# A change to a kernel

A Trainium2 kernel in raw Bass. Each change is traced through the code before it is run; then its result is given, and at the end why.

## The inputs

From the reference program:

~~~python
kernel_name = 'mk_gps_d2_gnn_r8_f89f3c'
~~~

The reference program's inputs, by name, type and shape:

~~~text
x: float32 [1250, 512]
src: int32 [21250]
dst: int32 [21250]
edge_weight: float32 [21250]
L0_gnn_Wp0: float32 [512, 512]
L0_gnn_bp0: float32 [512]
L0_gnn_Wl0: float32 [512, 512]
L0_gnn_bl0: float32 [512]
L0_gnn_Wr0: float32 [512, 512]
L0_gnn_g0: float32 [512]
L0_gnn_be0: float32 [512]
L0_gnn_Wp1: float32 [512, 512]
L0_gnn_bp1: float32 [512]
L0_gnn_Wl1: float32 [512, 512]
L0_gnn_bl1: float32 [512]
L0_gnn_Wr1: float32 [512, 512]
L0_gnn_g1: float32 [512]
L0_gnn_be1: float32 [512]
L0_gnn_Wp2: float32 [512, 512]
L0_gnn_bp2: float32 [512]
L0_gnn_Wl2: float32 [512, 512]
L0_gnn_bl2: float32 [512]
L0_gnn_Wr2: float32 [512, 512]
L0_mix_Wq: float32 [512, 512]
L0_mix_bq: float32 [512]
L0_mix_Wk: float32 [512, 512]
L0_mix_bk: float32 [512]
L0_mix_Wv: float32 [512, 512]
L0_mix_bv: float32 [512]
L0_mix_Wo: float32 [512, 512]
L0_mix_bo: float32 [512]
L0_mix_W1: float32 [512, 256]
L0_mix_b1: float32 [256]
L0_mix_W2: float32 [256, 512]
L0_mix_b2: float32 [512]
L0_mix_g1: float32 [512]
L0_mix_be1: float32 [512]
L0_mix_g2: float32 [512]
L0_mix_be2: float32 [512]
L0_ffn_Wg: float32 [512, 8]
L0_ffn_W1: float32 [8, 512, 256]
L0_ffn_b1: float32 [8, 256]
L0_ffn_W2: float32 [8, 256, 512]
L0_ffn_b2: float32 [8, 512]
L1_gnn_Wm: float32 [512, 256]
L1_gnn_bm: float32 [256]
L1_gnn_W1: float32 [512, 128]
L1_gnn_b1: float32 [128]
L1_gnn_gamma: float32 [128]
L1_gnn_beta: float32 [128]
L1_gnn_W2: float32 [128, 512]
L1_gnn_b2: float32 [512]
L1_mix_W_qkv: float32 [1536, 512]
L1_mix_W_proj: float32 [512, 512]
L1_mix_b_proj: float32 [512]
L1_ffn_Wr_sp: float32 [512, 8]
L1_ffn_br_sp: float32 [8]
L1_ffn_Wr_fq: float32 [512, 8]
L1_ffn_br_fq: float32 [8]
L1_ffn_Ws1: float32 [512, 256]
L1_ffn_bs1: float32 [256]
L1_ffn_Ws2: float32 [256, 512]
L1_ffn_bs2: float32 [512]
L1_ffn_W1_sp: float32 [8, 512, 256]
L1_ffn_b1_sp: float32 [8, 256]
L1_ffn_W2_sp: float32 [8, 256, 512]
L1_ffn_b2_sp: float32 [8, 512]
L1_ffn_W1_fq: float32 [8, 512, 256]
L1_ffn_b1_fq: float32 [8, 256]
L1_ffn_W2_fq: float32 [8, 256, 512]
L1_ffn_b2_fq: float32 [8, 512]
~~~

## The kernel

This version passes the check below. Parts that the changes do not touch are left out, as marked.

~~~python
from contextlib import ExitStack
import numpy as np
import concourse.bass as bass
from concourse import mybir
ALU = mybir.AluOpType
ACT = mybir.ActivationFunctionType
F32 = mybir.dt.float32
F32R = mybir.dt.float32r
BF16 = mybir.dt.bfloat16
I32 = mybir.dt.int32
I16 = mybir.dt.int16
X_AXIS = mybir.AxisListType.X
N = 1250
D = 512
TP = 125
NT = N // TP
KC = D // 128
CH = [(0, 500), (500, 500), (1000, 250)]
# ... lines 19 to 27 left out
HEADS = 8
# ... lines 29 to 32 left out
EPS = 1e-6
# ... lines 34 to 39 left out
AT_XX = AT_RAW + UNIT
# ... lines 41 to 51 left out
ROWS = ["bk", "bv", "bo", "mg1", "mbe1", "mb2", "mg2", "mbe2", "bp0", "bl0", "g0", "be0",
        "bp1", "bl1", "g1", "be1", "bp2", "bl2", "gnnA", "gnnB", "gnnb2", "bproj", "bs2"]
NROW = 5
COLS = {"bq": 0, "mb1": 4, "fb1": 6, "bs1": 6 + 2 * E0}
NCOL = 8 + 2 * E0
E = 8
ST = 128
# ... lines 59 to 64 stand in the diff
        self.free = 0
        self.a = 0
        self.d = 0
        self.stage = 0
        self.seq = 0
        self.unit = 0
# ... lines 71 to 74 left out
def program(nc, A, out):
    ctx = ExitStack()
    with ctx:
        def sb(name, shape, dt=F32):
            return ctx.enter_context(nc.sbuf_tensor(name, shape, dt))
        def sem(name):
            return ctx.enter_context(nc.semaphore(name))
# ... lines 82 to 86 left out
        ps = ctx.enter_context(nc.psum_tensor("ps", [128, 8, 512], F32))
# ... lines 88 to 97 left out
        XH = f32r_at("XH", AT_XX, [128, KC, N])
        XL = f32r_at("XL", AT_XX + KC * N, [128, KC, N])
        HH = f32r_at("HH", AT_XX + 2 * KC * N, [128, 2, N])
        HL = f32r_at("HL", AT_XX + 2 * KC * N + 2 * N, [128, 2, N])
# ... lines 102 to 106 left out
        V = sb("V", [128, 4, 512])
        rows = sb("rows", [128, NROW, D])
        BC = sb("BC", [128, 2, N])
# ... lines 110 to 113 left out
        ident = sb("ident", [128, 128])
        ones2 = sb("ones", [128, 2])
        ones = ones2[:, 0:1].to_broadcast([128, 128])
        mask_h = sb("mask_h", [128, KC, HEADS])
        mask_p = sb("mask_p", [128, 128])
        small = sb("small", [128, SMALL])
        R1t = R1[0:TP, :].rearrange("p (t d) -> p t d", t=NT)
        R2t = R2[0:TP, :].rearrange("p (t d) -> p t d", t=NT)
# ... lines 122 to 125 left out
        A2t = A2[0:TP, :].rearrange("p (t d) -> p t d", t=NT)
        A1c = A1[:, 0:KC * N].rearrange("p (k n) -> p k n", k=KC)
        A2c = A2[:, 0:KC * N].rearrange("p (k n) -> p k n", k=KC)
        Q0c = at(AT_Q, KC * N).rearrange("p (k n) -> p k n", k=KC)
        X0t = at(AT_XX, NT * D)[0:TP, :].rearrange("p (t d) -> p t d", t=NT)
# ... lines 131 to 143 left out
        rinv = sm(NT)
        valid = sm(NT)
        kvb = BC[:, 0, 0:512].rearrange("p (c e) -> p c e", c=KC)
        blkA = sm(KC * HEADS)
        blkB = sm(KC * HEADS)
        ksc = sm(KC)
        qsc = sm(KC)
        acc12 = sm(12)
        acc12b = sm(12)
        LG0 = _at[0]
        s80 = [sm(80) for _ in range(5)]
# ... lines 155 to 157 left out
        mtop = sm(80)
        gate = sm(20)
        epsc = sm(1)
# ... lines 161 to 166 left out
        MfA = A3[0:TP, :].rearrange("p (t d) -> p t d", t=NT)
        MfB = R1[0:TP, 0:NT * 256].rearrange("p (t d) -> p t d", t=NT)
# ... lines 169 to 198 left out
        slotf = bc(2 * NT)
        sloti = bc(2 * NT).bitcast(I32)
        wk = bc(160)
        backi = bc(6).bitcast(I32)
# ... lines 203 to 208 stand in the diff
        wst = [R2[0:TP, NT * 128 * i:NT * 128 * (i + 1)].rearrange("p (t e) -> p t e", t=NT) for i in range(2)]
        wtst = [R2[:, NT * 128 * (2 + i):NT * 128 * (2 + i) + N] for i in range(2)]
        _g = [AT_XX]
        def gr(k, p=128):
# ... lines 213 to 253 left out
        psum_full = sem("psum_full")
        psum_free = sem("psum_free")
        act_out = sem("act_out")
        dve_out = sem("dve_out")
# ... lines 258 to 269 left out
        oh_ready = sem("oh_ready")
        oh_used = sem("oh_used")
        bounds_ready = sem("bounds_ready")
        blk_full = sem("blk_full")
# ... lines 274 to 279 stand in the diff
        route_consts = sem("route_consts")
        onehot_ready = sem("onehot_ready")
        slot_ready = sem("slot_ready")
        tile_experts = sem("tile_experts")
# ... lines 284 to 306 left out
        def bank(j):
            return ps[:, j % 8, :]
        def end_stage(eng, n, k=3):
            n.stage += 1
            eng.drain().then_inc(stage_done, 1)
            eng.wait_ge(stage_done, 3 * n.stage)
        def row(name, w=D, o=0):
            return rows[0:TP, ROW_SLOT[name], o:o + w]
        def heads_dot(pe, n, qT, blk, eps):
# ... lines 316 to 329 left out
        def rows_attn(pe, n, qT):
            for t in range(NT):
                j = n.full
                pe.wait_ge(psum_free, j - 7)
                for c in range(KC):
                    last = pe.matmul(bank(j)[0:TP, 128 * c:128 * c + 128], lhsT=qT[:, c, TP * t:TP * t + TP],
                                     rhs=kvb[:, c, :], start=True, stop=True, skip_group_check=True)
                last.then_inc(psum_full, 1)
                n.full += 1
        def weighted_sums(pe, n, which):
            j = n.full
            pe.wait_ge(psum_free, j - 7)
            for c in range(KC):
                for t in range(NT):
                    last = pe.matmul(bank(j)[:, 8 * c:8 * c + 8], lhsT=R1t[:, t, 128 * c:128 * c + 128],
                                     rhs=s80[which][0:TP, 8 * t:8 * t + 8], start=t == 0, stop=t == NT - 1,
                                     skip_group_check=True)
            last.then_inc(psum_full, 1)
            n.full += 1
        def gate_logits(pe, n, o, w):
            j = n.full
            pe.wait_ge(psum_free, j - 7)
            for t in range(NT):
                s = slice(TP * t, TP * t + TP)
                mms = []
                for k in range(KC):
                    mms += [(XH[:, k, s], wgH[:, k, o:o + w]), (XH[:, k, s], wgL[:, k, o:o + w]),
                            (XL[:, k, s], wgH[:, k, o:o + w])]
                for i, (l, r) in enumerate(mms):
                    last = pe.matmul(bank(j)[0:TP, w * t:w * t + w], lhsT=l, rhs=r, start=i == 0,
# ... lines 360 to 365 stand in the diff
                    for i in range(4)]
        def graph_pe(pe, n):
            pe.wait_ge(bounds_ready, 1)
            pe.transpose(ps[0:128, 0, 0:TP], dstf[:, 0:128], ident[0:TP, 0:TP])
            pe.transpose(ps[0:NCH - 128, 1, 0:TP], dstf[:, 128:NCH], ident[0:TP, 0:TP]).then_inc(turn_full, 1)
            pe.wait_ge(bounds_ready, 2)
            pe.transpose(ps[0:2 * NB, 2, 0:128], bnd_v[:, 0, :, :].rearrange("p b two -> p (b two)"), ident[:, :])
            pe.transpose(ps[0:2 * NB, 2, 128:NCH],
                         bnd_v[0:NCH - 128, 1, :, :].rearrange("p b two -> p (b two)"),
                         ident[0:NCH - 128, 0:NCH - 128]).then_inc(turn_full, 1)
            pe.wait_ge(bounds_ready, 3)
            pe.transpose(ps[0:1, 3, 0:2 * NB], bnd_c[0:2 * NB, 0:1], ident[0:2 * NB, 0:2 * NB]).then_inc(turn_full, 1)
# ... lines 378 to 391 left out
            for b in range(NB):
# ... lines 393 to 397 left out
                def visits(c, start):
                    for i in range(VIS):
                        pe.wait_ge(oh_ready, pe.snap(chunks) + 1)
                        for t in range(NT):
                            last = pe.matmul(ps[:, 3 * (b % 2) + t // 4, 128 * (t % 4):128 * (t % 4) + 128],
# ... lines 403 to 405 left out
                                             skip_group_check=True)
# ... lines 407 to 694 left out
        def _(pe):
            n = Counts()
            def job(mms):
                j = n.full
                if j >= 8:
                    pe.wait_ge(psum_free, j - 7)
                last = None
                for i, (o, l, r) in enumerate(mms):
                    last = pe.matmul(o, lhsT=l, rhs=r, start=(i == 0), stop=(i == len(mms) - 1),
                                     skip_group_check=True)
                last.then_inc(psum_full, 1)
                n.full += 1
            def unit():
                u = n.unit
                pe.wait_ge(w_ready, u + 1)
                return wH[u % 2], wL[u % 2]
            def unit_done():
                n.unit += 1
                pe.drain().then_inc(w_used, 1)
            def gemm_cols(XHs, XLs, K, WHv, WLv, M, ready=None):
                for (c0, w) in CH:
                    for m in range(M):
                        o = bank(n.full)[:, 0:w]
                        mms = []
                        for k in range(K):
                            a, b = WHv[:, k, 128 * m:128 * m + 128], WLv[:, k, 128 * m:128 * m + 128]
                            mms += [(o, a, XHs[:, k, c0:c0 + w]), (o, b, XHs[:, k, c0:c0 + w]),
                                    (o, a, XLs[:, k, c0:c0 + w])]
                        job(mms)
# ... lines 724 to 734 left out
            def v4(w):
                return w.rearrange("p (k n) -> p k n", k=KC)
# ... lines 737 to 746 left out
            def turn_back(srcT):
                for t in range(NT):
                    j = n.full
                    if j >= 8:
                        pe.wait_ge(psum_free, j - 7)
                    for k in range(KC):
                        last = pe.transpose(bank(j)[0:TP, 128 * k:128 * k + 128],
                                            srcT[:, k, TP * t:TP * t + TP], ident[:, :])
                    last.then_inc(psum_full, 1)
                    n.full += 1
            def end():
                end_stage(pe, n)
            def normed(k=1):
                n.d += k
            def x_to_cols(src):
                turn(src)
                end()
# ... lines 764 to 820 left out
            for l in range(3):
                for _ in range(2):
                    H_, L_ = unit()
# ... lines 824 to 831 left out
                H_, L_ = unit()
# ... lines 833 to 857 left out
            pe.matmul(bank(n.full)[:, :], lhsT=lgs2[0:E0, :], rhs=b2f[0:E0, :], start=True, stop=True,
                      skip_group_check=True).then_inc(psum_full, 1)
            n.full += 1
            end()
            def expert(steps=1):
                d0 = n.d
                H_, L_ = unit()
                gemm_cols(XH, XL, KC, H_[:, 0:1024].rearrange("p (k n) -> p k n", k=KC),
                          L_[:, 0:1024].rearrange("p (k n) -> p k n", k=KC), 2)
                hidden_ready = lambda t: pe.wait_ge(dve_out, d0 + 2 * steps * (1 + min(t // 4, 2)))
                gemm_rows(HH, HL, 2, H_[:, 1024:2048].rearrange("p (k n) -> p k n", k=2),
                          L_[:, 1024:2048].rearrange("p (k n) -> p k n", k=2), D, hidden_ready)
                unit_done()
                n.d += 6 * steps
            for e in range(E0):
                expert(2)
            end()
# ... lines 875 to 936 stand in the diff
                    s = i
                    pe.wait_ge(slab_loaded[s], 16 * (half + 1))
                    for m in range(2):
                        slab = slab_of(s)
                        src = MfA if half == 0 else MfB
                        job([(bank(n.full)[:, 0:w], src[:, t, 128 * m:128 * m + 128], slab[:, t, 0:w])
                             for t in range(NT)])
            end()
            H_, L_ = unit()
# ... lines 946 to 982 left out
            H_, L_ = unit()
# ... lines 984 to 1092 left out
        def _(act):
            n = Counts()
            def end():
                if n.rows:
                    act.wait_ge(rows_loaded, 16 * n.rows)
                end_stage(act, n)
# ... lines 1099 to 1106 left out
            def copies(k, dst, func=ACT.Copy):
                for i in range(k):
                    j = n.full + i
                    act.wait_ge(psum_full, j + 1)
                    o, src = dst(i, bank(j))
                    act.activation(o, src, func).then_inc(psum_free, 1)
                n.full += k
                n.free += k
            def split_cols(K=KC, XHd=None):
                XHd = XH if XHd is None else XHd
                for t in range(NT):
                    act.wait_ge(psum_full, n.full + t + 1)
                    act.activation(XHd[:, 0:K, TP * t:TP * t + TP],
                                   bank(n.full + t)[:, 0:TP * K].rearrange("p (k e) -> p k e", k=K), ACT.Copy)\
                       .then_inc(act_out, 1)
                n.full += NT
                n.free += NT
                n.a += NT
# ... lines 1125 to 1130 left out
            def skip(full, a=0, d=0):
                n.full += full
                n.free += full
                n.a += a
                n.d += d
# ... lines 1136 to 1233 left out
            act.wait_ge(dve_out, n.d + 1)
            act.activation(pr[0:TP, 0:80], lg[0:TP, 0:80], ACT.Exp).then_inc(act_out, 1)
# ... lines 1236 to 1241 left out
            for e in range(E0):
                i = 0
                for (c0, w) in CH:
                    for m in range(2):
                        bias = cols[:, COLS["fb1"] + 2 * e + m:COLS["fb1"] + 2 * e + m + 1]
                        act.wait_ge(psum_free, n.free + i + 1)
                        for s in range(2):
                            v = V[:, 2 * (i % 2) + s, 0:w]
                            act.activation(v, v, ACT.Gelu, bias=bias).then_inc(act_out, 1)
                        act.wait_ge(dve_out, n.d + 2 * i + 1)
                        act.activation(HH[:, m, c0:c0 + w], V[:, 2 * (i % 2), 0:w], ACT.Copy).then_inc(act_out, 1)
# ... lines 1253 to 1256 left out
            norm()
            def load_slab(i):
                half, (c0, w) = i // 3, CH[i % 3]
                act.dma_start(slab_of(i % 3)[:, :, 0:w],
# ... lines 1261 to 1313 stand in the diff
                for m in range(2):
                    q = 2 * i + m
                    if half == 0:
                        act.wait_ge(psum_free, n.free + q + 1)
                        src = V[:, q % 4, 0:w]
# ... lines 1319 to 1321 left out
                    act.activation(XH[:, 2 * half + m, c0:c0 + w], src, ACT.Copy).then_inc(act_out, 1)
# ... lines 1323 to 1345 left out
            for (c0, w) in CH:
                for m in range(2):
                    if i == 1:
                        act.wait_ge(dve_out, n.d + 1)
                        act.activation(pr[0:TP, :], lg[0:TP, :], ACT.Exp).then_inc(act_out, 1)
                    act.wait_ge(pa_full, i + 1)
                    if i >= 4:
                        act.wait_ge(dve_out, n.d + 1 + i - 3)
                    act.activation(V[:, i % 4, 0:w], ps[:, i % 4, 0:w], ACT.Gelu,
                                   bias=cols[:, base + m:base + m + 1]).then_inc(pa_free, 1)
# ... lines 1356 to 1383 left out
        def _(dve):
            n = Counts()
            def end():
                end_stage(dve, n)
            def own(ins):
                ins.then_inc(dve_seq, 1)
                n.seq += 1
            def settle():
                dve.wait_ge(dve_seq, n.seq)
            def skip(full, a=0, d=0):
                n.full += full
                n.free += full
                n.a += a
                n.d += d
            def split_cols(K=KC, Hd=None, Ld=None):
                Hd, Ld = (XH, XL) if Hd is None else (Hd, Ld)
                for t in range(NT):
                    s = slice(TP * t, TP * t + TP)
                    dve.wait_ge(act_out, n.a + t + 1)
                    dve.tensor_tensor(Ld[:, 0:K, s],
                                      bank(n.full + t)[:, 0:TP * K].rearrange("p (k e) -> p k e", k=K),
                                      Hd[:, 0:K, s].bitcast(F32), ALU.subtract).then_inc(psum_free, 1)
                skip(NT, NT)
# ... lines 1407 to 1442 left out
            def add_rows(dst, other):
                for t in range(NT):
                    dve.wait_ge(psum_full, n.full + t + 1)
                    dve.tensor_tensor(dst(t), bank(n.full + t)[0:TP, 0:dst(t).shape[1]], other(t), ALU.add)\
                       .then_inc(psum_free, 1)
                skip(NT)
            def per_head(t, s):
                return s[0:TP, 8 * t:8 * t + 8].unsqueeze(2).to_broadcast([TP, HEADS, 64])
            def heads(ap):
                return ap.rearrange("p (h e) -> p h e", h=HEADS)
            def c8(b):
                return b.rearrange("p (c h) -> p c h", c=KC)
# ... lines 1455 to 1497 left out
                dve.tensor_tensor(R1t[:, t, :], bank(n.full + t)[0:TP, :], row("bk"), ALU.add).then_inc(psum_free, 1)
# ... lines 1499 to 1656 left out
            dve.tensor_copy(V[0:TP, 0, :], bank(n.full)[0:TP, :]).then_inc(psum_free, 1)
            dve.wait_ge(psum_free, n.free + 1)
# ... lines 1659 to 1662 left out
            for e in range(E0):
                def g_tail(i):
                    c0, w = CH[i // 2]
                    v0, v1 = V[:, 2 * (i % 2), 0:w], V[:, 2 * (i % 2) + 1, 0:w]
                    dve.wait_ge(act_out, n.a + 3 * i + 2)
                    dve.tensor_tensor(v0, v0, v1, ALU.add).then_inc(dve_out, 1)
                    dve.wait_ge(act_out, n.a + 3 * i + 3)
                    dve.tensor_tensor(HL[:, i % 2, c0:c0 + w], v0, HH[:, i % 2, c0:c0 + w].bitcast(F32), ALU.subtract)\
                       .then_inc(dve_out, 1)
                for i in range(6):
                    c0, w = CH[i // 2]
                    dve.wait_ge(dve_out, n.d + 2 * (i - 1))
# ... lines 1675 to 1682 left out
                add_rows(lambda t: R2t[:, t, :], lambda t: R2t[:, t, :])
            dve.wait_ge(psum_free, n.free)
            end()
            norm(R2t, R1t)
# ... lines 1687 to 1777 stand in the diff
                dve.wait_ge(act_out, n.a + q + 1)
                own(dve.tensor_tensor(XL[:, q % 2, c0:c0 + w], V[:, q % 4, 0:w],
                                      XH[:, q % 2, c0:c0 + w].bitcast(F32), ALU.subtract))
            for q in range(6):
                c0, w = CH[q // 2]
# ... lines 1783 to 1788 left out
            for q in range(6, 12):
                c0, w = CH[q // 2 - 3]
                dve.wait_ge(act_out, n.a + q + 1)
                dve.tensor_tensor(XL[:, 2 + q % 2, c0:c0 + w], bank(n.full + q)[:, 0:w],
                                  XH[:, 2 + q % 2, c0:c0 + w].bitcast(F32), ALU.subtract).then_inc(psum_free, 1)
# ... lines 1794 to 1796 left out
            dve.wait_ge(psum_free, n.free)
# ... lines 1798 to 1804 left out
            for t in range(NT):
                v = V[0:TP, t % 4, :]
                dve.wait_ge(psum_full, n.full + t + 1)
                dve.tensor_tensor(v, bank(n.full + t)[0:TP, :], row("gnnb2"), ALU.add).then_inc(psum_free, 1)
                dve.wait_ge(psum_free, n.free + t + 1)
# ... lines 1810 to 1815 left out
            dve.sem_inc(head_done, 1)
# ... lines 1817 to 1986 left out
~~~

## The check

Each version is built for the chip and then run in the instruction-level simulator with its race detector on. The run must end, and the outputs must be finite and agree with the reference within bounds. A version can fail by a data race, a semaphore race, a deadlock, NaN or inf, wrong values, a read of memory that it has not written, or a refusal by the build. The simulator fills memory that was never written with NaN and refuses most reads of bytes that still belong to an earlier tile.

## Change 1, to the kernel above

~~~diff
--- before.py
+++ after.py
@@ -59,6 +59,18 @@
 NS = (N - E) // ST + E
 HEAD = 3
 SMALL = 776
+WIDE = 104
+MIX = ([("q", i) for i in range(12)] + [("head", i) for i in range(2)] + [("k", i) for i in range(12)]
+       + [("v", t) for t in range(3)] + [("shift", 0)] + [("dot", i) for i in range(3)]
+       + [("v", t) for t in range(3, 6)]
+       + [x for i in range(3) for x in [("bq", 4 * i + m) for m in range(4)] + [("v", 6 + i)]]
+       + [("bk", m) for m in range(4)] + [("v", 9), ("shift", 1)]
+       + [("source", 0)] + [("bk", 4 + m) for m in range(4)] + [("source", 1)]
+       + [("bk", 8 + m) for m in range(4)] + [("source", 2)] + [("g", t) for t in range(4)]
+       + [("shift", 2)] + [("sink", i) for i in range(3)] + [("g", t) for t in range(4, 10)]
+       + [("back", t) for t in range(10)] + [("comp", 0)] + [("bf", i) for i in range(12)] + [("kv", 0)]
+       + [("x", i) for i in range(12)] + [("p", t) for t in range(10)] + [("rinv", i) for i in range(3)])
+MJ = {name: j for j, name in enumerate(MIX)}
 class Counts:
     def __init__(self):
         self.full = 0
@@ -203,6 +215,13 @@
         mgate = bc(6)
         itok = bc(NT)
         assert _bc[0] <= N
+        blkQ = small[:, LG0:LG0 + 160].rearrange("p (c m) -> p c m", c=KC)
+        blkK = small[:, LG0 + 160:LG0 + 320].rearrange("p (c m) -> p c m", c=KC)
+        spread = [V[:, i, 0:KC * WIDE].rearrange("p (c m) -> p c m", c=KC) for i in range(2)]
+        head_of = [HL[0:WIDE, 0, 512 * i:512 * i + 512].rearrange("p (c e) -> p c e", c=KC) for i in range(2)]
+        shift = mtop[0:40, 16:18]
+        esum = mtop[32:40, 0:3]
+        etot = mtop[32:40, 3:4]
         slab_home = [at(AT_Q, NT * 500), A1[:, 0:NT * 500], A2[:, 0:NT * 500]]
         def slab_of(i):
             return slab_home[i][0:TP, :].rearrange("p (t e) -> p t e", t=NT)
@@ -274,6 +293,25 @@
         turn_full = sem("turn_full")
         turn_free = sem("turn_free")
         wst_stored = [sem(f"wst_stored{i}") for i in range(2)]
+        mx_full = sem("mx_full")
+        mx_free = [sem(f"mx_free{b}") for b in range(8)]
+        heads_spread = sem("heads_spread")
+        sums_ready = sem("sums_ready")
+        blk_ready = sem("blk_ready")
+        shift_ready = sem("shift_ready")
+        dot_ready = sem("dot_ready")
+        inv_ready = sem("inv_ready")
+        hi_ready = sem("hi_ready")
+        lo_ready = sem("lo_ready")
+        clip_ready = sem("clip_ready")
+        exp_ready = sem("exp_ready")
+        sig_ready = sem("sig_ready")
+        comp_ready = sem("comp_ready")
+        comp_rows = sem("comp_rows")
+        v_scaled = sem("v_scaled")
+        kvb_ready = sem("kvb_ready")
+        xh_ready = sem("xh_ready")
+        xl_ready = sem("xl_ready")
         zeroed = sem("zeroed")
         head_done = sem("head_done")
         bank_loaded = [sem(f"bank_loaded{g}") for g in range(2)]
@@ -360,6 +398,340 @@
                                      stop=i == len(mms) - 1, skip_group_check=True)
             last.then_inc(psum_full, 1)
             n.full += 1
+        def mx_bank(name):
+            return ps[:, MJ[name] % 8, :]
+        def mx_wait(eng, name):
+            eng.wait_ge(mx_full, MJ[name] + 1)
+            return mx_bank(name)
+        def mx_evacuated(eng, name):
+            eng.wait_ge(mx_free[MJ[name] % 8], MJ[name] // 8 + 1)
+        def mx_sem(name):
+            return mx_free[MJ[name] % 8]
+        def mix1_pe(pe, n, unit, unit_done):
+            n.mx = 0
+            def begin(name):
+                assert MIX[n.mx] == name, (MIX[n.mx], name)
+                j = n.mx
+                n.mx += 1
+                if j >= 8:
+                    pe.wait_ge(mx_free[j % 8], j // 8)
+                return ps[:, j % 8, :]
+            def cols_gemm(kind):
+                H_, L_ = unit()
+                H4, L4 = (w.rearrange("p (k n) -> p k n", k=KC) for w in (H_, L_))
+                for i in range(12):
+                    c0, w = CH[i // 4]
+                    f = slice(128 * (i % 4), 128 * (i % 4) + 128)
+                    o = begin((kind, i))[:, 0:w]
+                    for k in range(KC):
+                        pe.matmul(o, lhsT=H4[:, k, f], rhs=XH[:, k, c0:c0 + w], start=k == 0, stop=False,
+                                  skip_group_check=True)
+                        pe.matmul(o, lhsT=L4[:, k, f], rhs=XH[:, k, c0:c0 + w], start=False, stop=False,
+                                  skip_group_check=True)
+                        last = pe.matmul(o, lhsT=H4[:, k, f], rhs=XL[:, k, c0:c0 + w], start=False, stop=k == KC - 1,
+                                         skip_group_check=True)
+                    last.then_inc(mx_full, 1)
+                unit_done()
+            def rows_gemm(name, t, H4, L4, nw):
+                o = begin(name)[0:TP, 0:nw]
+                s = slice(TP * t, TP * t + TP)
+                for k in range(KC):
+                    pe.matmul(o, lhsT=XH[:, k, s], rhs=H4[:, k, 0:nw], start=k == 0, stop=False, skip_group_check=True)
+                    pe.matmul(o, lhsT=XH[:, k, s], rhs=L4[:, k, 0:nw], start=False, stop=False, skip_group_check=True)
+                    last = pe.matmul(o, lhsT=XL[:, k, s], rhs=H4[:, k, 0:nw], start=False, stop=k == KC - 1,
+                                     skip_group_check=True)
+                last.then_inc(mx_full, 1)
+            def shift_job(i, blks):
+                o = begin(("shift", i))[0:40, 0:2]
+                for blk in blks:
+                    for c in range(KC):
+                        last = pe.matmul(o, lhsT=blk[:, c, :], rhs=epsc.to_broadcast([128, 2]),
+                                         start=(blk is blks[0] and c == 0), stop=(blk is blks[-1] and c == KC - 1),
+                                         skip_group_check=True)
+                last.then_inc(mx_full, 1)
+            def dot_job(name, i, pairs):
+                c0, w = CH[i]
+                o = begin(name)[0:40, 0:w]
+                for p, (blk, xT) in enumerate(pairs):
+                    for c in range(KC):
+                        last = pe.matmul(o, lhsT=blk[:, c, :], rhs=xT[:, c, c0:c0 + w], start=(p == 0 and c == 0),
+                                         stop=(p == len(pairs) - 1 and c == KC - 1), skip_group_check=True)
+                last.then_inc(mx_full, 1)
+            def spread_job(kind, which, i):
+                c0, w = CH[i // 4]
+                pe.matmul(begin((kind, i))[:, 0:w], lhsT=head_of[which][:, i % 4, :], rhs=HH[0:WIDE, 0, c0:c0 + w],
+                          start=True, stop=True, skip_group_check=True).then_inc(mx_full, 1)
+            cols_gemm("q")
+            pe.wait_ge(heads_spread, 1)
+            for i in range(2):
+                o = begin(("head", i))
+                for c in range(KC):
+                    last = pe.transpose(o[0:WIDE, 128 * c:128 * c + 128], spread[i][:, c, :], ident[:, :])
+                last.then_inc(mx_full, 1)
+            cols_gemm("k")
+            H_, L_ = unit()
+            Hv, Lv = (w.rearrange("p (k n) -> p k n", k=KC) for w in (H_, L_))
+            for t in range(3):
+                rows_gemm(("v", t), t, Hv, Lv, D)
+            pe.wait_ge(blk_ready, 2)
+            shift_job(0, [blkQ, blkK])
+            for i in range(3):
+                dot_job(("dot", i), i, [(blkQ, A1c), (blkK, A2c)])
+            for t in range(3, 6):
+                rows_gemm(("v", t), t, Hv, Lv, D)
+            for i in range(2):
+                mx_evacuated(pe, ("head", i))
+            for i in range(3):
+                pe.wait_ge(lo_ready, i + 1)
+                for m in range(4):
+                    spread_job("bq", 0, 4 * i + m)
+                rows_gemm(("v", 6 + i), 6 + i, Hv, Lv, D)
+            for m in range(4):
+                spread_job("bk", 1, m)
+            rows_gemm(("v", 9), 9, Hv, Lv, D)
+            unit_done()
+            pe.wait_ge(blk_ready, 3)
+            shift_job(1, [blkK])
+            for i in range(3):
+                dot_job(("source", i), i, [(blkK, A2c)])
+                if i < 2:
+                    for m in range(4):
+                        spread_job("bk", 1, 4 * i + 4 + m)
+            H_, L_ = unit()
+            Hg, Lg = (w[:, 0:1024].rearrange("p (k n) -> p k n", k=KC) for w in (H_, L_))
+            for t in range(4):
+                rows_gemm(("g", t), t, Hg, Lg, 256)
+            pe.wait_ge(blk_ready, 4)
+            shift_job(2, [blkQ])
+            for i in range(3):
+                dot_job(("sink", i), i, [(blkQ, A1c)])
+            for t in range(4, NT):
+                rows_gemm(("g", t), t, Hg, Lg, 256)
+            unit_done()
+            for t in range(NT):
+                o = begin(("back", t))
+                for k in range(KC):
+                    last = pe.transpose(o[0:TP, 128 * k:128 * k + 128], A2c[:, k, TP * t:TP * t + TP], ident[:, :])
+                last.then_inc(mx_full, 1)
+            pe.wait_ge(comp_ready, 1)
+            o = begin(("comp", 0))
+            for t in range(NT):
+                last = pe.transpose(o[0:TP, 8 * t:8 * t + 8], BC[32:40, 0, TP * t:TP * t + TP], ident[32:40, 32:40])
+            last.then_inc(mx_full, 1)
+            for i in range(12):
+                if i % 4 == 0:
+                    pe.wait_ge(lo_ready, 3 + i // 4 + 1)
+                spread_job("bf", 0, i)
+            o = begin(("kv", 0))
+            for t in range(NT):
+                mx_evacuated(pe, ("back", t))
+                pe.wait_ge(v_scaled, t + 1)
+                for c in range(KC):
+                    last = pe.matmul(o[:, 128 * c:128 * c + 128], lhsT=X0t[:, t, 128 * c:128 * c + 128],
+                                     rhs=R1t[:, t, 128 * c:128 * c + 128], start=(t == 0 and c == 0), stop=t == NT - 1,
+                                     skip_group_check=True)
+            last.then_inc(mx_full, 1)
+            pe.wait_ge(kvb_ready, 1)
+            for i in range(12):
+                c0, w = CH[i // 4]
+                pe.matmul(begin(("x", i))[:, 0:w], lhsT=kvb[:, i % 4, :], rhs=A1c[:, i % 4, c0:c0 + w], start=True,
+                          stop=True, skip_group_check=True).then_inc(mx_full, 1)
+            H_, L_ = unit()
+            Hp, Lp = (w.rearrange("p (k n) -> p k n", k=KC) for w in (H_, L_))
+            for t in range(NT):
+                pe.wait_ge(xl_ready, 4 * (1 + min(t // 4, 2)))
+                rows_gemm(("p", t), t, Hp, Lp, D)
+            unit_done()
+            for i, (c0, w) in enumerate(CH):
+                o = begin(("rinv", i))
+                for t in range(c0 // TP, (c0 + w) // TP):
+                    last = pe.matmul(o[:, TP * t - c0:TP * t - c0 + TP],
+                                     lhsT=rinv[0:TP, t:t + 1].to_broadcast([TP, 128]),
+                                     rhs=ident[0:TP, 0:TP], start=True, stop=True, skip_group_check=True)
+                last.then_inc(mx_full, 1)
+            assert n.mx == len(MIX)
+        def mix1_act(act, load_slab):
+            def sigmoids(kind, dst, sums):
+                for i in range(12):
+                    c0, w = CH[i // 4]
+                    o = mx_wait(act, (kind, i))
+                    act.activation(dst[:, i % 4, c0:c0 + w], o[:, 0:w], ACT.Sigmoid, accum_out=sums[:, i:i + 1])\
+                        .then_inc(mx_sem((kind, i)), 1)
+            def copy_v(t):
+                o = mx_wait(act, ("v", t))
+                act.activation(R1t[:, t, :], o[0:TP, :], ACT.Copy).then_inc(mx_sem(("v", t)), 1)
+            def copy_g(t):
+                o = mx_wait(act, ("g", t))
+                act.activation(MfA[:, t, :], o[0:TP, 0:256], ACT.Copy).then_inc(mx_sem(("g", t)), 1)
+            sigmoids("q", A1c, acc12)
+            for i in range(2):
+                o = mx_wait(act, ("head", i))
+                act.activation(head_of[i], o[0:WIDE, :].rearrange("p (c e) -> p c e", c=KC), ACT.Copy)\
+                    .then_inc(mx_sem(("head", i)), 1)
+            sigmoids("k", A2c, acc12b)
+            act.drain().then_inc(sums_ready, 1)
+            for t in range(3):
+                copy_v(t)
+            act.wait_ge(shift_ready, 1)
+            for i, (c0, w) in enumerate(CH):
+                o = mx_wait(act, ("dot", i))
+                act.activation(BC[0:40, 0, c0:c0 + w], o[0:40, 0:w], ACT.Identity, bias=shift[0:40, 0:1])\
+                    .then_inc(mx_sem(("dot", i)), 1)
+            for i, (c0, w) in enumerate(CH):
+                act.wait_ge(inv_ready, i + 1)
+                act.activation(HH[0:40, 0, c0:c0 + w], BC[0:40, 1, c0:c0 + w], ACT.Copy).then_inc(hi_ready, 1)
+            for t in range(3, NT):
+                copy_v(t)
+            act.wait_ge(shift_ready, 2)
+            for i, (c0, w) in enumerate(CH):
+                o = mx_wait(act, ("source", i))
+                act.activation(BC[32:40, 0, c0:c0 + w], o[32:40, 0:w], ACT.Identity, bias=shift[32:40, 0:1])\
+                    .then_inc(mx_sem(("source", i)), 1)
+            for t in range(4):
+                copy_g(t)
+            for i, (c0, w) in enumerate(CH):
+                act.wait_ge(clip_ready, i + 1)
+                act.activation(BC[32:40, 0, c0:c0 + w], BC[32:40, 0, c0:c0 + w], ACT.Exp, accum_out=esum[:, i:i + 1])
+            act.drain().then_inc(exp_ready, 1)
+            act.wait_ge(shift_ready, 3)
+            for i, (c0, w) in enumerate(CH):
+                o = mx_wait(act, ("sink", i))
+                act.activation(BC[0:8, 0, c0:c0 + w], o[0:8, 0:w], ACT.Sigmoid, bias=shift[0:8, 0:1])\
+                    .then_inc(mx_sem(("sink", i)), 1)
+            for t in range(4, NT):
+                copy_g(t)
+            for i, (c0, w) in enumerate(CH):
+                act.wait_ge(inv_ready, 3 + i + 1)
+                act.activation(HH[0:8, 0, c0:c0 + w], BC[0:8, 0, c0:c0 + w], ACT.Copy).then_inc(hi_ready, 1)
+            for t in range(NT):
+                o = mx_wait(act, ("back", t))
+                act.activation(X0t[:, t, :], o[0:TP, :], ACT.Copy).then_inc(mx_sem(("back", t)), 1)
+            for i in range(12):
+                c0, w = CH[i // 4]
+                o = mx_wait(act, ("bf", i))
+                act.activation(A2c[:, i % 4, c0:c0 + w], o[:, 0:w], ACT.Copy).then_inc(mx_sem(("bf", i)), 1)
+            load_slab(0)
+            for i in range(12):
+                c0, w = CH[i // 4]
+                mx_evacuated(act, ("x", i))
+                act.activation(XH[:, i % 4, c0:c0 + w], V[:, i % 4, 0:w], ACT.Copy).then_inc(xh_ready, 1)
+            load_slab(1)
+            load_slab(2)
+            act.wait_ge(xl_ready, 12)
+            for i, (c0, w) in enumerate(CH):
+                o = mx_wait(act, ("rinv", i))
+                act.activation(BC[:, 0, c0:c0 + w], o[:, 0:w], ACT.Copy).then_inc(mx_sem(("rinv", i)), 1)
+        def mix1_dve(dve, n, own, settle, row, heads, per_head):
+            def head_block(k, sums, blk, o):
+                own(dve.tensor_tensor(ksc, sums[:, 0:4], sums[:, 4:8], ALU.add))
+                settle()
+                own(dve.tensor_tensor(ksc, ksc, sums[:, 8:12], ALU.add))
+                settle()
+                dve.scalar_tensor_tensor(blk[:, :, o:o + 8], ksc.unsqueeze(2).to_broadcast([128, KC, HEADS]), EPS,
+                                         mask_h[:, :, :], ALU.add, ALU.mult).then_inc(blk_ready, 1)
+                dve.wait_ge(blk_ready, k)
+            def shift_out(i):
+                o = mx_wait(dve, ("shift", i))
+                dve.tensor_scalar(shift[:, 0:1], o[0:40, 0:1], EPS, None, ALU.add).then_inc(mx_sem(("shift", i)), 1)
+                mx_evacuated(dve, ("shift", i))
+                dve.sem_inc(shift_ready, 1)
+            def weighted(kind, xT, sums):
+                for i in range(12):
+                    c0, w = CH[i // 4]
+                    o = mx_wait(dve, (kind, i))
+                    if i >= 4:
+                        mx_evacuated(dve, (kind, i - 4))
+                    dve.scalar_tensor_tensor(V[:, i % 4, 0:w], o[:, 0:w], 1.0, xT[:, i % 4, c0:c0 + w], ALU.mult, ALU.mult,
+                                             accum_out=sums[:, i:i + 1]).then_inc(mx_sem((kind, i)), 1)
+                own(dve.drain())
+                settle()
+            for i in range(2):
+                own(dve.memset(V[:, i, 0:KC * WIDE], 0.0))
+            own(dve.memset(small[:, LG0:LG0 + 320], 0.0))
+            settle()
+            own(dve.tensor_copy(HH[32:64, 0, :], V[32:64, 1, 0:1].to_broadcast([32, N])))
+            settle()
+            for i in range(2):
+                for j in range(2):
+                    o = 32 * i + 64 * j
+                    own(dve.tensor_copy(spread[i][:, :, o:o + 8], mask_h[:, :, :]))
+            settle()
+            dve.sem_inc(heads_spread, 1)
+            own(dve.tensor_tensor(R2t, R2t, row("bproj").unsqueeze(1).to_broadcast([TP, NT, D]), ALU.add))
+            settle()
+            dve.wait_ge(sums_ready, 1)
+            head_block(1, acc12b, blkQ, 0)
+            head_block(2, acc12, blkK, 32)
+            shift_out(0)
+            for i, (c0, w) in enumerate(CH):
+                mx_evacuated(dve, ("dot", i))
+                dve.reciprocal(BC[0:40, 1, c0:c0 + w], BC[0:40, 0, c0:c0 + w]).then_inc(inv_ready, 1)
+            for i, (c0, w) in enumerate(CH):
+                dve.wait_ge(hi_ready, i + 1)
+                dve.tensor_tensor(HH[64:104, 0, c0:c0 + w], BC[0:40, 1, c0:c0 + w], HH[0:40, 0, c0:c0 + w].bitcast(F32),
+                                  ALU.subtract).then_inc(lo_ready, 1)
+            weighted("bq", A1c, acc12)
+            head_block(3, acc12, blkK, 32)
+            shift_out(1)
+            weighted("bk", A2c, acc12b)
+            head_block(4, acc12b, blkQ, 0)
+            shift_out(2)
+            for i, (c0, w) in enumerate(CH):
+                mx_evacuated(dve, ("source", i))
+                dve.tensor_scalar(BC[32:40, 0, c0:c0 + w], BC[32:40, 0, c0:c0 + w], 1.0, -1.0, ALU.min, ALU.max)\
+                    .then_inc(clip_ready, 1)
+            dve.wait_ge(exp_ready, 1)
+            own(dve.tensor_reduce(etot, esum, X_AXIS, ALU.add))
+            settle()
+            own(dve.reciprocal(etot, etot))
+            settle()
+            dve.tensor_scalar(BC[32:40, 0, :], BC[32:40, 0, :], etot, float(N) / 8.0, ALU.mult, ALU.mult)\
+                .then_inc(comp_ready, 1)
+            for i, (c0, w) in enumerate(CH):
+                mx_evacuated(dve, ("sink", i))
+                dve.tensor_tensor(BC[0:8, 0, c0:c0 + w], BC[0:8, 0, c0:c0 + w], BC[0:8, 1, c0:c0 + w], ALU.mult)\
+                    .then_inc(inv_ready, 1)
+            for i, (c0, w) in enumerate(CH):
+                dve.wait_ge(hi_ready, 3 + i + 1)
+                dve.tensor_tensor(HH[64:72, 0, c0:c0 + w], BC[0:8, 0, c0:c0 + w], HH[0:8, 0, c0:c0 + w].bitcast(F32),
+                                  ALU.subtract).then_inc(lo_ready, 1)
+            o = mx_wait(dve, ("comp", 0))
+            dve.tensor_copy(s80[4][0:TP, :], o[0:TP, 0:80]).then_inc(mx_sem(("comp", 0)), 1)
+            mx_evacuated(dve, ("comp", 0))
+            for t in range(NT):
+                mx_evacuated(dve, ("v", t))
+                dve.tensor_tensor(heads(R1t[:, t, :]), heads(R1t[:, t, :]), per_head(t, s80[4]), ALU.mult)\
+                    .then_inc(v_scaled, 1)
+            o = mx_wait(dve, ("kv", 0))
+            dve.tensor_tensor(kvb, o.rearrange("p (c e) -> p c e", c=KC),
+                              mask_p[:, :].unsqueeze(1).to_broadcast([128, KC, 128]), ALU.mult).then_inc(mx_sem(("kv", 0)), 1)
+            mx_evacuated(dve, ("kv", 0))
+            dve.sem_inc(kvb_ready, 1)
+            def low_part(i):
+                c0, w = CH[i // 4]
+                dve.wait_ge(xh_ready, i + 1)
+                dve.tensor_tensor(XL[:, i % 4, c0:c0 + w], V[:, i % 4, 0:w], XH[:, i % 4, c0:c0 + w].bitcast(F32),
+                                  ALU.subtract).then_inc(xl_ready, 1)
+            for i in range(12):
+                c0, w = CH[i // 4]
+                o = mx_wait(dve, ("x", i))
+                mx_evacuated(dve, ("bf", i))
+                if i >= 4:
+                    dve.wait_ge(xl_ready, i - 3)
+                dve.tensor_tensor(V[:, i % 4, 0:w], o[:, 0:w], A2c[:, i % 4, c0:c0 + w], ALU.mult)\
+                    .then_inc(mx_sem(("x", i)), 1)
+                if i >= 1:
+                    low_part(i - 1)
+            low_part(11)
+            for t in range(NT):
+                mx_evacuated(dve, ("g", t))
+            own(dve.tensor_tensor(MfA, MfA, row("gnnA", 256).unsqueeze(1).to_broadcast([TP, NT, 256]), ALU.add))
+            settle()
+            own(dve.tensor_tensor(MfB, MfA, rinv[0:TP, :].unsqueeze(2).to_broadcast([TP, NT, 256]), ALU.mult))
+            for t in range(NT):
+                o = mx_wait(dve, ("p", t))
+                dve.tensor_tensor(R2t[:, t, :], o[0:TP, :], R2t[:, t, :], ALU.add).then_inc(mx_sem(("p", t)), 1)
+            settle()
         def load_bounds(eng, regs, g):
             eng.reg_load(regs, bnd_i[0:1, 8 * g:8 * g + 8])
             return [(eng.snap(regs[2 * i], min_val=0, max_val=NCH - 2 * VIS), eng.snap(regs[2 * i + 1], min_val=2 * VIS, max_val=NCH))
@@ -875,62 +1247,7 @@
             normed()
             end()
             x_to_cols(lambda t: R1t[:, t, :])
-            for _ in range(2):
-                H_, L_ = unit()
-                gemm_cols(XH, XL, KC, v4(H_), v4(L_), KC)
-                unit_done()
-            end()
-            heads_dot(pe, n, A1c, blkA, 1)
-            heads_dot(pe, n, A2c, blkB, 1)
-            end()
-            turn_back(A1c)
-            end()
-            weighted_sums(pe, n, 0)
-            end()
-            turn_back(A2c)
-            end()
-            weighted_sums(pe, n, 1)
-            end()
-            heads_dot(pe, n, A1c, blkA, 1)
-            heads_dot(pe, n, A2c, blkB, 1)
-            normed(2)
-            end()
-            job([(bank(n.full)[:, 0:80], ones[0:TP, :], s80[4][0:TP, :])])
-            end()
-            H_, L_ = unit()
-            gemm_rows(XH, XL, KC, v4(H_), v4(L_), D)
-            unit_done()
-            H_, L_ = unit()
-            gemm_rows(XH, XL, KC, H_[:, 0:1024].rearrange("p (k n) -> p k n", k=KC),
-                      L_[:, 0:1024].rearrange("p (k n) -> p k n", k=KC), 256)
-            unit_done()
-            end()
-            j = n.full
-            pe.wait_ge(psum_free, j - 7)
-            for c in range(KC):
-                for t in range(NT):
-                    last = pe.matmul(bank(j)[:, 128 * c:128 * c + 128], lhsT=R1t[:, t, 128 * c:128 * c + 128],
-                                     rhs=A2t[:, t, 128 * c:128 * c + 128], start=t == 0, stop=t == NT - 1,
-                                     skip_group_check=True)
-            last.then_inc(psum_full, 1)
-            n.full += 1
-            end()
-            rows_attn(pe, n, A1c)
-            end()
-            x_to_cols(lambda t: R1t[:, t, :])
-            H_, L_ = unit()
-            gemm_rows(XH, XL, KC, v4(H_), v4(L_), D)
-            unit_done()
-            end()
-            for (c0, w) in CH:
-                j = n.full
-                pe.wait_ge(psum_free, j - 7)
-                for t in range(c0 // TP, (c0 + w) // TP):
-                    last = pe.matmul(bank(j)[:, TP * t - c0:TP * t - c0 + TP],
-                                     lhsT=rinv[0:TP, t:t + 1].to_broadcast([TP, 128]),
-                                     rhs=ident[0:TP, 0:TP], start=True, stop=True, skip_group_check=True)
-                last.then_inc(psum_full, 1)
-                n.full += 1
+            mix1_pe(pe, n, unit, unit_done)
             end()
             for half in range(2):
                 for i, (c0, w) in enumerate(CH):
@@ -1261,53 +1578,11 @@
                               d_wt[0:N, c0:c0 + w].rearrange("(t p) e -> p t e", p=TP) if half == 0
                               else d_w[:, :, c0:c0 + w].rearrange("t p e -> p t e"))\
                    .then_inc(slab_loaded[i % 3], 16)
-            load_slab(0)
             load_rows("gnnA", "gnnB", "gnnb2", "bproj")
             end()
             split_cols()
             end()
-            for (dst, sums) in ((A1c, acc12), (A2c, acc12b)):
-                i = 0
-                for (c0, w) in CH:
-                    for m in range(KC):
-                        act.wait_ge(psum_full, n.full + i + 1)
-                        act.activation(dst[:, m, c0:c0 + w], bank(n.full + i)[:, 0:w], ACT.Sigmoid,
-                                       accum_out=sums[:, 4 * (i // 4) + m:4 * (i // 4) + m + 1]).then_inc(psum_free, 1)
-                        i += 1
-                skip(12)
-            act.wait_ge(psum_free, n.free)
-            end()
-            skip(2)
-            end()
-            copies(NT, lambda t, b: (R1t[:, t, :], b[0:TP, :]))
-            end()
-            skip(1)
-            end()
-            copies(NT, lambda t, b: (R1t[:, t, :], b[0:TP, :]))
-            end()
-            skip(1)
-            end()
-            act.wait_ge(dve_out, n.d + 1)
-            act.activation(s80[2][0:TP, :], s80[2][0:TP, :], ACT.Sigmoid).then_inc(act_out, 1)
-            act.wait_ge(dve_out, n.d + 2)
-            act.activation(s80[4][0:TP, :], s80[4][0:TP, :], ACT.Exp).then_inc(act_out, 1)
-            skip(2, 2, 2)
-            end()
-            skip(1)
-            end()
-            skip(2 * NT)
-            end()
-            skip(1)
-            end()
-            load_slab(2)
-            skip(NT)
-            end()
-            load_slab(1)
-            split_cols()
-            end()
-            skip(NT)
-            end()
-            copies(3, lambda i, b: (BC[:, 0, CH[i][0]:CH[i][0] + CH[i][1]], b[:, 0:CH[i][1]]))
+            mix1_act(act, load_slab)
             end()
             for i in range(6):
                 half, (c0, w) = i // 3, CH[i % 3]
@@ -1687,91 +1962,7 @@
             end()
             split_cols()
             end()
-            skip(24)
-            dve.wait_ge(psum_free, n.free)
-            for (sums, col, blk) in ((acc12, qsc, blkB), (acc12b, ksc, blkA)):
-                own(dve.tensor_tensor(col, sums[:, 0:4], sums[:, 4:8], ALU.add))
-                settle()
-                own(dve.tensor_tensor(col, col, sums[:, 8:12], ALU.add))
-                settle()
-                own(dve.scalar_tensor_tensor(c8(blk), col.unsqueeze(2).to_broadcast([128, KC, HEADS]), EPS,
-                                             mask_h[:, :, :], ALU.add, ALU.mult))
-                settle()
-            end()
-            for i in range(2):
-                dve.wait_ge(psum_full, n.full + 1)
-                dve.tensor_scalar(s80[2 + i][0:TP, :], bank(n.full)[0:TP, 0:80], EPS, None, ALU.add)\
-                   .then_inc(psum_free, 1)
-                skip(1)
-                dve.wait_ge(psum_free, n.free)
-                own(dve.reciprocal(s80[i][0:TP, :], s80[2 + i][0:TP, :]))
-            settle()
-            end()
-            skip(NT)
-            end()
-            for (i, blk) in ((0, blkB), (1, blkA)):
-                dve.wait_ge(psum_full, n.full + 1)
-                dve.scalar_tensor_tensor(c8(blk), bank(n.full)[:, 0:32].rearrange("p (c h) -> p c h", c=KC), EPS,
-                                         mask_h[:, :, :], ALU.add, ALU.mult).then_inc(psum_free, 1)
-                skip(1)
-                dve.wait_ge(psum_free, n.free)
-                end()
-                if i == 0:
-                    skip(NT)
-                    end()
-            dve.wait_ge(psum_full, n.full + 1)
-            dve.tensor_scalar(s80[2][0:TP, :], bank(n.full)[0:TP, 0:80], EPS, None, ALU.add).then_inc(dve_out, 1)
-            dve.sem_inc(psum_free, 1)
-            dve.wait_ge(psum_full, n.full + 2)
-            dve.tensor_scalar(s80[4][0:TP, :], bank(n.full + 1)[0:TP, 0:80], EPS, None, ALU.add).then_inc(psum_free, 1)
-            dve.wait_ge(psum_free, n.free + 2)
-            dve.tensor_scalar(s80[4][0:TP, :], s80[4][0:TP, :], 1.0, -1.0, ALU.min, ALU.max).then_inc(dve_out, 1)
-            dve.wait_ge(act_out, n.a + 1)
-            own(dve.tensor_tensor(s80[2][0:TP, :], s80[2][0:TP, :], s80[0][0:TP, :], ALU.mult))
-            settle()
-            skip(2, 2, 2)
-            end()
-            dve.wait_ge(psum_full, n.full + 1)
-            own(dve.tensor_reduce(mtop[0:TP, 0:8], bank(n.full)[0:TP, 0:80].rearrange("p (t h) -> p h t", h=8),
-                                  X_AXIS, ALU.add))
-            settle()
-            dve.sem_inc(psum_free, 1)
-            own(dve.reciprocal(mtop[0:TP, 8:16], mtop[0:TP, 0:8]))
-            settle()
-            own(dve.scalar_tensor_tensor(s80[3][0:TP, :].rearrange("p (t h) -> p t h", h=8),
-                                         s80[4][0:TP, :].rearrange("p (t h) -> p t h", h=8), float(N) / 8.0,
-                                         mtop[0:TP, 8:16].unsqueeze(1).to_broadcast([TP, NT, 8]), ALU.mult, ALU.mult))
-            settle()
-            skip(1)
-            end()
-            for t in range(NT):
-                dve.wait_ge(psum_full, n.full + t + 1)
-                dve.tensor_tensor(heads(A2t[:, t, :]), heads(bank(n.full + t)[0:TP, :]), per_head(t, s80[3]), ALU.mult)\
-                   .then_inc(psum_free, 1)
-            skip(NT)
-            add_rows(lambda t: MfA[:, t, :], lambda t: row("gnnA", 256))
-            end()
-            dve.wait_ge(psum_full, n.full + 1)
-            dve.tensor_tensor(kvb, bank(n.full).rearrange("p (c e) -> p c e", c=KC),
-                              mask_p[:, :].unsqueeze(1).to_broadcast([128, KC, 128]), ALU.mult).then_inc(psum_free, 1)
-            skip(1)
-            end()
-            for t in range(NT):
-                dve.wait_ge(psum_full, n.full + t + 1)
-                dve.tensor_tensor(heads(R1t[:, t, :]), heads(bank(n.full + t)[0:TP, :]), per_head(t, s80[2]), ALU.mult)\
-                   .then_inc(psum_free, 1)
-            skip(NT)
-            end()
-            split_cols()
-            end()
-            own(dve.tensor_tensor(R2t, R2t, row("bproj").unsqueeze(1).to_broadcast([TP, NT, D]), ALU.add))
-            settle()
-            add_rows(lambda t: R2t[:, t, :], lambda t: R2t[:, t, :])
-            dve.wait_ge(psum_free, n.free)
-            end()
-            own(dve.tensor_tensor(MfB, MfA, rinv[0:TP, :].unsqueeze(2).to_broadcast([TP, NT, 256]), ALU.mult))
-            settle()
-            skip(3)
+            mix1_dve(dve, n, own, settle, row, heads, per_head)
             end()
             def msg_tail(q):
                 c0, w = CH[q // 2]
~~~

### Trace

1. The diff, in order.
- Constants: `WIDE = 104`, the job list `MIX`, and the index `MJ`, with bank `MJ % 8`.
- Views: `blkQ`/`blkK` in `small`, `spread` in V, `head_of` in HL, and `shift`, `esum`, `etot` in `mtop`.
- Semaphores: `mx_full`, eight `mx_free`, and eighteen handoff semaphores.
- Helpers `mx_*`, then `mix1_pe`, `mix1_act` and `mix1_dve`, touching A1, A2, A3, R1, R2, BC, HH, HL, XH, XL, V and all PSUM banks.
- The three engine bodies: each old chain of stages becomes one call; `load_slab(0)` moves into the call.

2. Job numbers. q is 0-11, head 12-13, k 14-25, v0-2 26-28, shift0 29, dot 30-32, v3-5 33-35. The bq/v6-8 groups take 36-50. Then bk0-3 are 51-54, v9 55, shift1 56, source0 57, bk4-7 58-61, source1 62, bk8-11 63-66, source2 67. Then g0-3 are 68-71, shift2 72, sink 73-75, g4-9 76-81, back 82-91, comp 92, bf 93-104, kv 105, x 106-117, p 118-127, rinv 128-130. `mix1_pe` issues them in this order: its source loop adds bk4-7 after source0 and bk8-11 after source1. The `assert MIX[n.mx] == name` lines hold, with 131 jobs.

3. Could two evacuators confuse an `mx_free` count? Job j waits `mx_free[j % 8] >= j // 8` before it writes, and each job has one evacuation. Job 41 (bank 1) needs 5, reached by 1, 9, 17, 25, 33. Each increment is gated by the previous one, so each wait has one meaning. `mx_full` has a single in-order producer. This closes.

4. Stage and counter balance. Each engine drops 13 `end()` calls and keeps the final one. The two `dve_out` increments and the two `act_out` increments of the Sigmoid and Exp on `s80` go with PE's `normed(2)` and the two `skip(2, 2, 2)`. Weight units stay q, k, v, g, p. Loader waits are left out.

5. Are all 104 rows under `spread_job` written? `HH[32:64]` is zeroed through V. `HH[0:40]` comes from ACT, and `HH[64:104]` from DVE. Rows 8:32 have zero blk columns, so their dot is 0 and `shift` is 1e-6; the reciprocal 1e6 is finite and meets zero weights in `head_of`. For bf, only rows 0:8 and 64:72 carry weight through `head_of[0]`. No NaN follows. The starting partitions 0, 32 and 64 are quadrant starts, and DVE's two SBUF inputs share quadrant 0 in the `lo_ready` subtraction.

6. Small regions. `blkQ` and `blkK` use LG0 to LG0+320, while `s80[4]` starts at LG0+320. `shift` is mtop column 16, and `esum`/`etot` are columns 0-3. There is no overlap among these.

7. V reuse. `weighted` waits for its own evacuation four jobs back. For x, `dve.wait_ge(xl_ready, i - 3)` comes before V is rewritten: at i = 4 it needs 1, and that subtraction follows ACT's `xh_ready` 1. At i = 11 it needs 8. This closes.

8. Does X0t trample XH? It spans 5120 floats, covering XH (5000) and 120 of XL. Its first write waits for back0 (82), after g9 (81) on PE, and the Trainium skill says matmuls complete in program order. XH is rewritten only after x jobs, which follow kv. This closes. Slabs 1 and 2 wait through all `mx_evacuated(act, ("x", i))`, so A1c and A2c are released.

9. Deadlock around the first handoff. v3-5 (33-35) reuse banks 1-3, whose previous jobs 25, 26, 27 are evacuated by ACT before or beside dot. bq0 (36) needs `lo_ready` 1: dot0 on ACT, reciprocal on DVE, hi on ACT, lo on DVE. Job 41 needs v3, which ACT copies after three hi copies, all independent of job 41. No cycle appears. Later, comp 92 needs `comp_ready`, set after `exp_ready`, which needs clip; clip needs source evacuations only. bf waits for `lo_ready` 4-6, needing sink and hi, whose inputs precede back. kv waits for `v_scaled`, which follows comp. All progress.

10. `shift` is one column reused three times. Writer: DVE's `dve.tensor_scalar(shift[:, 0:1], o[0:40, 0:1], ...)`. Readers: ACT's `bias=shift[0:40, 0:1]` for dot, `shift[32:40, 0:1]` for source, `shift[0:8, 0:1]` for sink. Before `shift_out(1)`, DVE has run `mx_evacuated(dve, ("dot", i))` for all three, so the first reuse is ordered.

11. Is `shift_out(2)` ordered after ACT's source reads? It writes rows 0:40, including 32:40. DVE runs `weighted("bk", ...)`, `head_block(4, ...)`, then `shift_out(2)`, and only afterwards `mx_evacuated(dve, ("source", i))`. The bk jobs carry no ACT wait of their own on DVE; any ordering must come through PE's `mx_full` 73.

12. PE's waits up to job 72: source0 (57, bank 1) is covered by job 65 needing `mx_free[1] >= 8`. source1 (62, bank 6) is covered by job 70 needing `mx_free[6] >= 8`. source2 (67, bank 3) has its bank reused first by job 75, sink2. Jobs 68, 69, 71 and 72 wait on banks 4, 5, 7, 0, whose preceding jobs 60, 61, 63, 64 are DVE's bk6, bk7, bk8, bk9. `blk_ready` 4 is also DVE's. Thus PE can raise `mx_full` to 73 without the source2 activation having run.

13. ACT may therefore still be waiting to issue or executing source2 with `bias=shift[32:40, 0:1]` while DVE overwrites those same words. `shift_ready` orders only the write-to-read direction, and the last source read has no return edge before the write. In a usual schedule ACT may finish long before, so values may survive; the ordering is absent all the same.

14. Remaining places. DVE's clip waits for source evacuation; ACT's sink bias waits for `shift_ready` 3; the kvb write into BC follows comp, and the hi copies are waited through `hi_ready`. kv's single `start` at t = 0, c = 0 clears the bank once, and the other column blocks overwrite first, as the Trainium skill states for clear written-bits. These close.

15. The fault found is the unordered ACT read and DVE write of `shift[32:40, 0:1]` between source2 and `shift_out(2)`. Nothing earlier fails by the printed lines. With a race detector on, a data race is the forecast; the remaining doubt is whether it judges by ordering or only by overlap in time.

Verdict before the run: it fails with a data race (chance of passing: 14 in 100).

### Result

The version failed with a data race.

~~~text
RaceCondition: Single-core race (core 0)
WRITE(small) without proper synchronization with prior op READ(small) which is Activation instruction #503, but this WRITE is only synchronized with Activation instructions through #502.
Prior Instruction I-16942 : ACT Activation wait:S[mx_full]>=68 out=[dt.float32@BC_set+81000:[[2500, 8], [1, 250]]] in=[dt.float32@ps_set+132608:[[4096, 8], [1, 250]], dt.float32@small_set+25514:[[776, 8], [1, 1]], 1, 0] func=ActivationFunctionType.Identity  update:S[mx_free3]++1
Current Instruction I-21499 : DVE TensorScalarPtr wait:S[mx_full]>=73 out=[dt.float32@small_set+682:[[776, 40], [1, 1]]] in=[dt.float32@ps_set:[[4096, 40], [1, 1]], 0.000001] op0=AluOpType.add reverse0=False op1=AluOpType.bypass reverse1=False apply_transpose=False is_tensor_scalar_addr=False is_scalar_tensor_tensor=False is_tensor_tensor_scan=False negate_second_output=False  update:S[mx_free0]++1
~~~

## Trying a fix

Steps 11 to 13 found it. READ #503 is the source2 activation, `wait:S[mx_full]>=68` on job 67; the WRITE is `shift_out(2)` at `mx_full` 73. DVE must wait for the three source evacuations before that write, since PE's path to job 72 proves nothing about source2.

~~~diff
--- before.py
+++ after.py
@@ -676,4 +676,6 @@
             weighted("bk", A2c, acc12b)
             head_block(4, acc12b, blkQ, 0)
+            for i in range(3):
+                mx_evacuated(dve, ("source", i))
             shift_out(2)
             for i, (c0, w) in enumerate(CH):
~~~

The added waits reach `mx_free[3] >= 9`, raised by source2 itself, so its bias read precedes the rewrite. Source activations need only `shift_ready` 2 and jobs through 67, none needing `shift_out(2)`, so no cycle arises. The next increment on bank 3 is sink2, behind PE's wait. The dot reads before `shift_out(1)` are already covered. A second fault, hidden by the first, remains the main doubt. Chance of passing: 84 in 100.

The patched version passed the check.

The run confirms that this order removes the report; a chip was not tried. The patch cures the fault, and the change stays whole. "DVE must wait for the three source evacuations" is false: source2's alone suffices, as source0 and source1 were already ordered. The patch gives up running `shift_out(2)` beside source2 and leaves the same waits in the clip loop redundant. The code shows no second place to mend.

## Why change 1 failed

A write must be ordered after every earlier read of the same words by another engine; the race message states this rule. The Trainium skill says engines run independently and unsynchronised access is a real hazard, so the kernel could compute wrong values on a chip. A late source2 would take 0 + EPS, since columns 32:40 of `blkQ` stay zero. The timing and the size of the error are not run.

Before the change there was no `shift` column: DVE added `EPS` itself, into `s80`, and `end()` barriers separated the stages.

The trace in hindsight. The forecast was right, and steps 11 to 13 decided it; their job, bank and count figures recount correctly.

Step 1 is false in "eighteen handoff semaphores": the added list from `heads_spread` to `xl_ready` has 17. Step 9 is false in "clip needs source evacuations only": DVE issues the clip after `shift_out(2)`, so it also needs `mx_full` 73. PE reaches 73 without the clip, so no cycle follows, and the patched version ran to its end.

Step 4's 13 `end()` calls recount on all three engines: on PE, 12 stand in the removed lines and the thirteenth is the `end()` inside the removed call of `x_to_cols`.

The result settles step 15's doubt: the detector judges by ordering.

To carry over. When the same words pass several values between engines, check for an edge from each reading engine's last read to the next write. If that edge runs through bank reuse, find which later job reuses each reader's bank and whether it comes before the signal the writer waits for.
